# A change to a kernel

A Trainium2 kernel in raw Bass. Each change is traced through the code before it is run; then its result is given, and at the end why.

## The inputs

The reference program's inputs, by name, type and shape:

~~~text
L0_attn_x: float32 [8, 256, 128]
L0_attn_Wq: float32 [512, 128]
L0_attn_Wk: float32 [512, 128]
L0_attn_Wv: float32 [1024, 128]
L0_attn_Wg: float32 [1024, 128]
L0_attn_Wo: float32 [128, 1024]
L0_attn_gn_weight: float32 [1024]
L0_attn_gn_bias: float32 [1024]
L0_ffn_ln1_g: float32 [128]
L0_ffn_ln1_b: float32 [128]
L0_ffn_w_qkv: float32 [128, 384]
L0_ffn_b_qkv: float32 [384]
L0_ffn_w_o: float32 [128, 128]
L0_ffn_b_o: float32 [128]
L0_ffn_ln2_g: float32 [128]
L0_ffn_ln2_b: float32 [128]
L0_ffn_gate_w: float32 [128, 8]
L0_ffn_gate_b: float32 [8]
L0_ffn_W1: float32 [8, 128, 512]
L0_ffn_b1: float32 [8, 512]
L0_ffn_W2: float32 [8, 512, 128]
L0_ffn_b2: float32 [8, 128]
~~~

## The kernel

This version passes the check below. Parts that the changes do not touch are left out, as marked.

~~~python
from contextlib import ExitStack
import numpy as np
import concourse.bass as bass
from concourse import mybir
F32 = mybir.dt.float32
F32R = mybir.dt.float32r
U32 = mybir.dt.uint32
ALU = mybir.AluOpType
ACT = mybir.ActivationFunctionType
AX = mybir.AxisListType
P = 128
SEQ = 256
D = 128
CT = 4
CH = CT * P
CB = CH // SEQ
EPS = 1e-5
HA, DK = 16, 8
GA = 4
E, FT = 8, 4
HR, DR = 8, 64
# ... lines 22 to 24 left out
        self.sem, self.per = sem, per
    def __call__(self, n, k):
        return n * self.per + k
def constants(NT):
# ... lines 29 to 43 left out
    mask = np.zeros((P, 2), np.float32)
# ... lines 45 to 47 left out
    return {
        "c_ident": np.eye(P, dtype=np.float32), "c_cos": cos, "c_sin": sin,
        "c_decay": dec.astype(np.float32).reshape(P, HR * 3 * P),
        "c_iota": np.tile(np.arange(E, dtype=np.float32), (P, 1)), "c_mask": mask,
    }
def build(nc, a, out):
    x_d = a["L0_attn_x"]
    NTOK = x_d.shape[0] * x_d.shape[1]
    NT = NTOK // P
    NCH = NTOK // CH
    ctx = ExitStack()
    scope = [ctx]
    with ctx:
        def sb(name, shape, dt=F32):
            return scope[0].enter_context(nc.sbuf_tensor(name, shape, dt))
        def sg(name, per):
            return Signal(ctx.enter_context(nc.semaphore(name)), per)
        x_sb = sb("x_sb", [P, NT, D])
        w1 = sb("w1", [P, E, FT * P])
        w2 = sb("w2", [P, E, FT, D])
        wqkv = sb("wqkv", [P, 3 * D])
        wqp = sb("wqp", [P, GA, 4, 4, DK])
        wkp = sb("wkp", [P, GA, 4, 4, DK])
        wo = sb("wo", [P, D])
        gate_w = sb("gate_w", [P, E])
        b2 = sb("b2", [E, D])
        bqkv = sb("bqkv", [1, 3 * D])
        bqp = sb("bqp", [1, 2, GA, 4, 4, DK])
        one1 = sb("one1", [1, 1])
        bqk = sb("bqk", [P, 2, GA])
        bv_bc = sb("bv_bc", [P, D])
        bo_bc = sb("bo_bc", [P, D])
        gb_bc = sb("gb_bc", [P, E])
        vec_rows = sb("vec_rows", [52, P])
        vec = sb("vec", [P, 52])
        ident = sb("ident", [P, P])
# ... lines 84 to 86 left out
        iota = sb("iota", [P, E])
        mask = sb("mask", [P, 2])
# ... lines 89 to 92 left out
        rwo = sb("rwo", [P, HR, D])
        mhalf = sb("mhalf", [P, CT])
        B1, GNW, GNB, G1, L1B, G2, L2B = 0, 32, 40, 48, 49, 50, 51
        vaug = sb("vaug", [P, CT, HA, 32])
# ... lines 97 to 102 left out
        z = sb("z", [P, CT, D])
        ffn_only = ExitStack()
        scope[0] = ffn_only
        xn = sb("xn", [P, CT, D])
        hT = sb("hT", [P, CH])
        tqk = sb("tqk", [P, 2, CH])
        hi = sb("hi", [P, 2, CH], F32R)
        qp = sb("qp", [P, GA, CH], F32R)
        kp = sb("kp", [P, GA, CH], F32R)
        qm = sb("qm", [P, 2, SEQ], F32R)
        pt = sb("pt", [P, 2, 2, 2 * SEQ])
        ou = sb("ou", [P, 2, SEQ])
        rec = sb("rec", [P, 2, 2, 4])
        o_tm = sb("o_tm", [P, CT, D])
        oT = sb("oT", [P, CH])
        x1 = sb("x1", [P, CT, D])
# ... lines 119 to 125 stand in the diff
        tix = sb("tix", [P, CT, 8], U32)
        tif = sb("tif", [P, CT, 2])
        dv = sb("dv", [P, CT])
        ev = sb("ev", [P, CT])
        den = sb("den", [P, CT])
        gw1 = sb("gw1", [P, CT])
# ... lines 132 to 137 stand in the diff
        tmp = sb("tmp", [P, 2, CH])
        ffn_only.close()
        scope[0] = ctx
        zT = sb("zT", [P, CH])
        ra = sb("ra", [P, 2, CH])
        rb = sb("rb", [P, 2, CH])
        qr = sb("qr", [P, 4, CH])
        kr = sb("kr", [P, 4, CH])
        vr = sb("vr", [P, CT, HR * P])
        th = sb("th", [P, 2, CH])
        sgT = sb("sgT", [P, HR, CH])
# ... lines 149 to 153 left out
        on = sb("on", [P, 2, SEQ])
        yT = sb("yT", [P, HR, CH])
        ps = ctx.enter_context(nc.psum_tensor("ps", [P, 8, 512], F32))
        ld = {k: ctx.enter_context(nc.semaphore("ld_" + k)) for k in ("x", "w", "r", "moe")}
        zeroed = sg("zeroed", 0)
        spread = sg("spread", 0)
        vec_ps = sg("vec_ps", 0)
        vec_sb = sg("vec_sb", 0)
        rw_ps = sg("rw_ps", 0)
        rw_sb = sg("rw_sb", 0)
        rot_w = sg("rot_w", 0)
# ... lines 165 to 172 stand in the diff
            chain=1 + 16 * 3).items()}
        stored = ctx.enter_context(nc.semaphore("stored"))
        passed = ctx.enter_context(nc.semaphore("passed"))
        x_flat = x_sb[:].rearrange("p n d -> p (n d)")
        x_tok = x_d.rearrange("b (t p) d -> p (b t) d", p=P)
        out_tok = out.rearrange("b (t p) d -> p (b t) d", p=P)
        NLD_W, NLD_MOE, NLD_R = 17, 3, 8
        block = ctx.enter_context(nc.Block())
# ... lines 181 to 198 stand in the diff
            e.wait_ge(sig.sem, sig(n, k))
            e.sem_inc(passed)
        @block.sync
        def _(e):
            e.dma_start(x_sb[:], x_tok).then_inc(ld["x"], 16)
            for dst, src in (
                (ident[:], a["c_ident"]), (wqkv[:], a["L0_ffn_w_qkv"]),
                (bqkv[:], a["L0_ffn_b_qkv"].unsqueeze(0)),
# ... lines 207 to 209 left out
                (vec_rows[G1:G1 + 1, :], a["L0_ffn_ln1_g"].unsqueeze(0)),
                (vec_rows[L1B:L1B + 1, :], a["L0_ffn_ln1_b"].unsqueeze(0)),
                (vec_rows[G2:G2 + 1, :], a["L0_ffn_ln2_g"].unsqueeze(0)),
                (vec_rows[L2B:L2B + 1, :], a["L0_ffn_ln2_b"].unsqueeze(0)),
                (mask[:], a["c_mask"]), (iota[:], a["c_iota"]),
                (bv_bc[:], a["L0_ffn_b_qkv"][2 * D:3 * D].partition_broadcast(P)),
                (bo_bc[:], a["L0_ffn_b_o"].partition_broadcast(P)),
                (gb_bc[:], a["L0_ffn_gate_b"].partition_broadcast(P)),
                (wo[:], a["L0_ffn_w_o"]), (gate_w[:], a["L0_ffn_gate_w"]),
            ):
                e.dma_start(dst, src).then_inc(ld["w"], 16)
            e.dma_start(w1[:], a["L0_ffn_W1"].rearrange("e d f -> d e f")).then_inc(ld["moe"], 16)
            e.dma_start(w2[:], a["L0_ffn_W2"].rearrange("e (k f) d -> f e k d", f=P)).then_inc(ld["moe"], 16)
            e.dma_start(b2[:], a["L0_ffn_b2"]).then_inc(ld["moe"], 16)
# ... lines 224 to 230 left out
            with e.Fori(0, NCH) as c:
                wait(e, f["x_done"], c + NCH, 1)
                e.dma_start(out_tok[:, bass.ds(c * CT, CT), :], x_sb[:, bass.ds(c * CT, CT), :]).then_inc(stored, 16)
            e.wait_ge(stored, 16 * NCH)
        def rsqrt_chain(e, steps, chain, n, k0, last):
            for i, ins in enumerate(steps):
                if i:
                    wait_alone(e, chain, n, k0 + i)
                done = ins()
                if i + 1 < len(steps):
                    done.then_inc(chain.sem, 1)
            done.then_inc(last.sem, 1)
        def pool_tt(e, o, a0, a1, op):
            return lambda: e.tensor_tensor(o, a0, a1, op)
        def pool_ve(e, o, v):
            return lambda: e.tensor_scalar(o, v, 1.0, EPS, ALU.mult, ALU.add)
        class PoolFfn:
            @staticmethod
            def pre(e, n, c):
                wait_alone(e, f["stat"], n, 8)
                rsqrt_chain(e, [
                    pool_ve(e, ln_t[:, 0, :], mv[:, :, 1]),
                    pool_tt(e, r1[:], ln_t[:, 0, :], mhalf[:], ALU.pow),
                    pool_tt(e, ln_t[:, 1, :], r1[:], r1[:], ALU.mult),
                    pool_tt(e, ln_t[:, 2, :], ln_t[:, 1, :], mv[:, :, 1], ALU.mult),
                    pool_ve(e, ln_t[:, 3, :], ln_t[:, 2, :]),
# ... lines 257 to 297 stand in the diff
                pool_ve(e, ln_t[:, 0, :], mv[:, :, 1]),
                pool_tt(e, r1[:], ln_t[:, 0, :], mhalf[:], ALU.pow)], r["chain"], n, 0, r["rstd"])
            for i in range(8):
                wait(e, r["rab"], n, 2 * i + 2)
                e.tensor_tensor((kr if i % 2 else qr)[:, i // 2, :], ra[:, i % 2, :], rb[:, i % 2, :], ALU.add).then_inc(r["rot"].sem, 1)
            def gated(u):
                wait(e, r["on"], n, u + 1)
                h, lo = u % HR, u // HR * SEQ
                e.tensor_tensor(yT[:, h, lo:lo + SEQ], on[:, u % 2, :], sgT[:, h, lo:lo + SEQ], ALU.mult).then_inc(r["yT"].sem, 1)
            wait(e, r["sgT"], n, 8)
            for u in range(16):
# ... lines 309 to 312 left out
                rsqrt_chain(e, [
                    pool_ve(e, ors[:, b, 0, :], omv[:, b, :, 1]),
                    pool_tt(e, ors[:, b, 1, :], ors[:, b, 0, :], mhalf[:, 0:2], ALU.pow),
                    lambda: e.tensor_tensor(ors[:, b, 2, :], ors[:, b, 1, :], omv[:, b, :, 0], ALU.mult),
                    lambda: e.tensor_scalar(ors[:, b, 3, :], ors[:, b, 2, :], -1.0, 1.0, ALU.mult, ALU.mult)], r["chain"], n, 1 + 3 * u, r["ors"])
# ... lines 318 to 321 left out
        def _(e):
            e.memset(mhalf[:], -0.5).then_inc(zeroed.sem, 1)
            e.memset(vaug[:], 0.0).then_inc(zeroed.sem, 1)
            e.memset(msp[:], 0.0).then_inc(zeroed.sem, 1)
            e.wait_ge(zeroed.sem, 3)
            e.memset(vaug[:, :, :, DK:DK + 1], 1.0).then_inc(zeroed.sem, 1)
            e.wait_ge(ld["w"], 16 * NLD_W)
            run_ffn(e, PoolFfn, 0)
            with e.Fori(0, NCH) as c:
                pool_ret(e, c)
            run_ffn(e, PoolFfn, 1)
# ... lines 333 to 338 left out
        class DveFfn:
            @staticmethod
            def stats(e, n, c):
                norm_stats(e, n, lambda t: x_flat[:, bass.ds((c * CT + t) * D, D)], st, mv, f["stat"])
            @staticmethod
            def rows(e, n, c):
                wait(e, f["stat"], n, 8)
                wait(e, f["rstd"], n, 1)
                for t in range(CT):
                    e.tensor_scalar(z[:, t, :], x_flat[:, bass.ds((c * CT + t) * D, D)], mv[:, t, 0:1], r12[:, t:t + 1],
                                    ALU.subtract, ALU.mult).then_inc(f["z"].sem, 1)
            @staticmethod
            def pre(e, n, c):
                DveFfn.stats(e, n, c)
                DveFfn.rows(e, n, c)
            @staticmethod
            def weigh(e, n, s):
                bb, g = divmod(s, GA)
                wait(e, f["oqp"], n, s + 1)
                o = ps[:, 5, 0:SEQ].rearrange("p (q j k) -> p q j k", q=2, k=32)
                e.reciprocal(rec[:, s % 2, :, :], o[:, :, :, DK]).then_inc(f["rec"].sem, 1)
                wait(e, f["rec"], n, s + 1)
                e.tensor_tensor(o_tm[:, 2 * bb:2 * bb + 2, 32 * g:32 * g + 32].rearrange("p q (j k) -> p q j k", k=DK), o[:, :, :, 0:DK],
                                rec[:, s % 2, :, :].unsqueeze(3).broadcast_to([P, 2, 4, DK]), ALU.mult).then_inc(f["o_tm"].sem, 1)
            @staticmethod
            def biggest(e, n, s):
                for pr in range(2):
                    wait(e, f["s_ps"], n, 2 * s + pr + 1)
# ... lines 367 to 387 stand in the diff
                    e.tensor_tensor(qm[:, s % 2, :], ps[:, 5, 0:SEQ], qp[:, g, bb * SEQ:(bb + 1) * SEQ].bitcast(F32), ALU.add).then_inc(f["qm"].sem, 1)
                    if ahead and s == 5:
                        DveFfn.stats(e, n + 1, c + 1)
                    if ahead and s == 6:
# ... lines 392 to 443 stand in the diff
                for t in range(CT):
                    e.max(top[:, t, :], lg[:, t, :]).then_inc(f["top"].sem, 1)
                wait(e, f["top"], n, 4)
                e.tensor_tensor(dv[:], top[:, :, 1], top[:, :, 0], ALU.subtract).then_inc(f["dv"].sem, 1)
                for t in range(CT):
# ... lines 449 to 456 stand in the diff
                e.tensor_tensor(gw2[:], ev[:], gw1[:], ALU.mult).then_inc(f["gw"].sem, 1)
                wait(e, f["gw"], n, 3)
                wait(e, f["dv"], n, 2)
                for t in range(CT):
# ... lines 461 to 472 stand in the diff
            norm_stats(e, n, x_tile, st, mv, r["stat"])
            wait(e, r["stat"], n, 8)
            wait(e, r["rstd"], n, 1)
            for t in range(CT):
                e.tensor_scalar(z[:, t, :], x_tile(t), mv[:, t, 0:1], r1[:, t:t + 1], ALU.subtract, ALU.mult).then_inc(r["z"].sem, 1)
            for i in range(8):
                for k, (table, dst) in enumerate(((cos, ra), (sin, rb))):
                    m = 2 * i + k
                    wait(e, r["qkp"], n, m + 1)
                    if i >= 2:
                        wait(e, r["rot"], n, i - 1)
                    e.tensor_tensor(dst[:, i % 2, :].rearrange("p (b t) -> p b t", b=CB), ps[:, m % 8, :].rearrange("p (b t) -> p b t", b=CB),
                                    table[:].unsqueeze(1).broadcast_to([P, CB, SEQ]), ALU.mult).then_inc(r["rab"].sem, 1)
            for i in range(8):
                wait(e, r["th"], n, i + 1)
                e.scalar_tensor_tensor(sgT[:, i, :], th[:, i % 2, :], 1.0, ps[:, i, :], ALU.add, ALU.mult).then_inc(r["sgT"].sem, 1)
# ... lines 489 to 498 left out
            for u in range(16):
# ... lines 500 to 502 left out
                e.tensor_tensor(sc[:, u % 2, :], ps[:, u % 2, 0:3 * P], decay[:, u % HR, :], ALU.mult).then_inc(r["sc"].sem, 1)
# ... lines 504 to 507 left out
            xc = x_flat[:, bass.ds(c * CH, CH)]
            e.tensor_tensor(xc, ps[:, 6, :], xc, ALU.add).then_inc(r["x_done"].sem, 1)
        @block.vector
        def _(e):
            e.memset(wqp[:], 0.0).then_inc(spread.sem, 1)
            e.memset(wkp[:], 0.0).then_inc(spread.sem, 1)
# ... lines 514 to 517 left out
            for k, wp in enumerate((wqp, wkp)):
                for part in range(3):
                    e.tensor_copy(wp[:, :, :, part, :], wqkv[:, k * D:(k + 1) * D].rearrange("p (g j k) -> p g j k", g=GA, k=DK)).then_inc(spread.sem, 1)
                    e.tensor_copy(bqp[:, k, :, :, part, :], bqkv[:, k * D:(k + 1) * D].rearrange("p (g j k) -> p g j k", g=GA, k=DK)).then_inc(spread.sem, 1)
# ... lines 522 to 525 left out
            run_ffn(e, DveFfn, 0)
            e.wait_ge(f["x_done"].sem, NCH)
# ... lines 528 to 531 left out
            e.tensor_scalar(dst[:, :, 0, :], src[:, :, 1, :], -1.0, None, ALU.mult).then_inc(rot_w.sem, 1)
            e.tensor_copy(dst[:, :, 1, :], src[:, :, 0, :]).then_inc(rot_w.sem, 1)
            with e.Fori(0, NCH) as c:
                dve_ret(e, c, c)
            e.wait_ge(r["x_done"].sem, NCH)
            run_ffn(e, DveFfn, 1)
        class ActFfn:
            @staticmethod
            def pre(e, n, c):
                pass
            @staticmethod
            def evac_out(e, n, s):
# ... lines 544 to 546 left out
                e.activation(ou[:, s % 2, :], ps[:, 4, 0:SEQ], ACT.Identity).then_inc(f["ou"].sem, 1)
            @staticmethod
            def hidden(e, n, piece):
                x, k = divmod(piece, 4)
                if x == E:
                    return
                wait(e, f["zps"], n, piece + 1)
                if k == 0 and x >= 2:
                    wait(e, f["outp"], n, x - 1)
# ... lines 556 to 572 stand in the diff
                    if s:
# ... lines 574 to 608 stand in the diff
            def experts(e, n, c):
                for piece in range(PIECES):
                    ActFfn.hidden(e, n, piece)
        def act_ret(e, n):
            wait(e, r["zTp"], n, 1)
            e.activation(zT[:], ps[:, 7, :], ACT.Identity).then_inc(r["zT"].sem, 1)
            for i in range(8):
                wait(e, r["vp"], n, i + 1)
                e.activation(vr[:, i // 2, (i % 2) * 512:(i % 2 + 1) * 512], ps[:, i, :], ACT.Identity).then_inc(r["vr"].sem, 1)
            for i in range(8):
# ... lines 619 to 621 left out
                e.activation(th[:, i % 2, :], ps[:, i, :], ACT.Tanh, scale=0.5).then_inc(r["th"].sem, 1)
            def affine(u):
# ... lines 624 to 627 left out
                e.activation(on[:, u % 2, :], ps[:, 4 + u % 2, 0:SEQ], ACT.Identity, scale=vec[:, GNW + h:GNW + h + 1],
                             bias=vec[:, GNB + h:GNB + h + 1]).then_inc(r["on"].sem, 1)
            for u in range(16):
# ... lines 631 to 634 left out
                for q in range(2):
                    e.activation(oh[:, b, q, :], ps[:, 2 + b, q * P:(q + 1) * P], ACT.Identity, scale=ors[:, b, 1, q:q + 1],
                                 bias=ors[:, b, 3, q:q + 1]).then_inc(r["oh"].sem, 1)
# ... lines 638 to 641 left out
        def _(e):
            e.wait_ge(vec_ps.sem, 2)
            e.activation(vec[:], ps[:, 0, 0:52], ACT.Identity).then_inc(vec_sb.sem, 1)
            e.activation(bqk[:], ps[:, 1, 0:8].rearrange("p (k g) -> p k g", k=2), ACT.Identity).then_inc(vec_sb.sem, 1)
            e.wait_ge(vec_sb.sem, 2)
            run_ffn(e, ActFfn, 0)
            for i in range(8):
                e.wait_ge(rw_ps.sem, i + 1)
                if i < 6:
                    e.activation(rw[:, 4 * i:4 * i + 4, :], ps[:, i, :].rearrange("p (k o) -> p k o", k=4), ACT.Identity).then_inc(rw_sb.sem, 1)
                else:
                    e.activation(rwo[:, 4 * (i - 6):4 * (i - 6) + 4, :], ps[:, i, :].rearrange("p (k o) -> p k o", k=4), ACT.Identity, scale=0.5).then_inc(rw_sb.sem, 1)
            with e.Fori(0, NCH) as c:
                act_ret(e, c)
            run_ffn(e, ActFfn, 1)
        def transposes(e, dst, src, sig):
            for t in range(CT):
                last = e.transpose(dst(t), src(t), ident[:])
            last.then_inc(sig.sem, 1)
        class PeFfn:
            @staticmethod
            def pre(e, n, c):
                pass
            @staticmethod
            def scores(e, n, s, pr):
# ... lines 667 to 669 left out
                if u == 0:
                    wait(e, f["pack"], n, 8)
                else:
                    wait(e, f["smax"], n, u)
                for q in range(2):
                    for jj in range(2):
                        j = 32 * (2 * pr + jj)
                        last = e.matmul(ps[:, jj, q * SEQ:(q + 1) * SEQ], qp[j:j + 32, g, lo + q * P:lo + (q + 1) * P],
                                        kp[j:j + 32, g, lo:lo + SEQ], start=True, stop=True)
                last.then_inc(f["s_ps"].sem, 1)
            @staticmethod
            def scores_t(e, n, s, pr):
# ... lines 682 to 688 left out
                for q in range(2):
                    for jj in range(2):
                        j = 32 * (2 * pr + jj)
                        last = e.matmul(ps[:, 2 + jj, q * SEQ:(q + 1) * SEQ], kp[j:j + 32, g, lo + q * P:lo + (q + 1) * P],
                                        qm[j:j + 32, s % 2, :], start=True, stop=True)
                last.then_inc(f["st_ps"].sem, 1)
            @staticmethod
            def values(e, n, s, pr):
                bb, g = divmod(s, GA)
                u = 2 * s + pr
                if u == 0:
                    wait(e, f["vaug"], n, 1)
# ... lines 701 to 703 left out
                for jj in range(2):
                    j = 2 * pr + jj
                    for k in range(2):
                        last = e.matmul(ps[32 * j:32 * j + 32, 4, 0:SEQ], vaug[:, 2 * bb + k, 4 * g + j, :], pt[:, u % 2, jj, k * SEQ:(k + 1) * SEQ],
                                        start=(k == 0), stop=(k == 1), tile_position=(0, 32 * j))
                last.then_inc(f["pv"].sem, 1)
            @staticmethod
            def out_t(e, n, s):
                wait(e, f["ou"], n, s + 1)
                if s == 7:
                    wait(e, f["o_tm"], n, 7)
                for q in range(2):
                    last = e.transpose(ps[:, 5, q * P:(q + 1) * P], ou[:, s % 2, q * P:(q + 1) * P], ident[:])
                last.then_inc(f["oqp"].sem, 1)
            @staticmethod
# ... lines 719 to 725 stand in the diff
                    if k == 0:
# ... lines 727 to 732 stand in the diff
                    if k == 3:
# ... lines 734 to 747 stand in the diff
                        wait(e, f["o_tm"], n, s - 1)
                    for q in range(2):
                        last = e.transpose(ps[:, 5, q * P:(q + 1) * P], msp[:, s % 2, q, :], ident[:])
                    last.then_inc(f["mTp"].sem, 1)
                    if s < 7:
                        PeFfn.scores(e, n, s + 1, 0)
                    fill(1)
                    PeFfn.scores_t(e, n, s, 0)
                    if s:
                        PeFfn.values(e, n, s - 1, 1)
                    if s < 7:
# ... lines 759 to 824 stand in the diff
                    PeFfn.expert_piece(e, n, piece)
        def pe_ret(e, n):
            wait(e, r["z"], n, 4)
            transposes(e, lambda t: ps[:, 7, t * P:(t + 1) * P], lambda t: z[:, t, :], r["zTp"])
            wait(e, r["zT"], n, 1)
            for m in range(16):
                hp, k = divmod(m, 4)
                if m >= 8:
                    wait(e, r["rab"], n, m - 7)
                w = (rrot if k % 2 else rw)[:, hp + 4 * (k // 2), :]
                e.matmul(ps[:, m % 8, :], w, zT[:], start=True, stop=True).then_inc(r["qkp"].sem, 1)
            for i in range(8):
                wait(e, r["rab"], n, 9 + i)
                t, half = divmod(i, 2)
                w = rw[:, 8 + 4 * half:12 + 4 * half, :].rearrange("p k o -> p (k o)")
# ... lines 840 to 865 left out
            def normed_t(u):
                b = u % 2
                wait(e, r["oh"], n, 2 * u + 2)
                if u >= 2:
                    wait(e, r["on"], n, u - 1)
                for q in range(2):
                    last = e.transpose(ps[:, 4 + b, q * P:(q + 1) * P], oh[:, b, q, :], ident[:])
                last.then_inc(r["ohTp"].sem, 1)
# ... lines 874 to 881 left out
            for t in range(CT):
                for h in range(HR):
                    last = e.matmul(ps[:, 6, t * D:(t + 1) * D], yT[:, h, t * P:(t + 1) * P], rwo[:, h, :], start=(h == 0), stop=(h == HR - 1))
            last.then_inc(r["wop"].sem, 1)
        @block.tensor
        def _(e):
            e.wait_ge(ld["w"], 16 * NLD_W)
            e.transpose(ps[:, 0, 0:52], vec_rows[:], ident[0:52, 0:52]).then_inc(vec_ps.sem, 1)
            e.wait_ge(spread.sem, 17)
            for k in range(2):
                for g in range(GA):
                    last = e.matmul(ps[:, 1, 4 * k + g:4 * k + g + 1], bqp[:, k, g, :, :, :].rearrange("p j a k -> p (j a k)"), one1[:], start=True, stop=True)
            last.then_inc(vec_ps.sem, 1)
# ... lines 895 to 898 left out
            e.wait_ge(f["x_done"].sem, NCH)
            for i in range(8):
                for k in range(4):
                    src = ret_in[:, 4 * i + k, :] if i < 6 else wo_in[:, (4 * (i - 6) + k) * P:(4 * (i - 6) + k + 1) * P]
                    last = e.transpose(ps[:, i, k * P:(k + 1) * P], src, ident[:])
                last.then_inc(rw_ps.sem, 1)
# ... lines 905 to 922 left out
~~~

## The check

Each version is built for the chip and then run in the instruction-level simulator with its race detector on. The run must end, and the outputs must be finite and agree with the reference within bounds. A version can fail by a data race, a semaphore race, a deadlock, NaN or inf, wrong values, a read of memory that it has not written, or a refusal by the build. The simulator fills memory that was never written with NaN and refuses most reads of bytes that still belong to an earlier tile.

## Change 1, to the kernel above

~~~diff
--- before.py
+++ after.py
@@ -119,7 +119,7 @@
         st2 = sb("st2", [P, CT, 6])
         mv2 = sb("mv2", [P, CT, 2])
         r2 = sb("r2", [P, CT])
-        z2 = sb("z2", [P, CT, D])
+        h2n = sb("h2n", [P, CH])
         h2T = sb("h2T", [P, CH])
         lg = sb("lg", [P, CT, E])
         top = sb("top", [P, CT, 8])
@@ -132,6 +132,7 @@
         gw2 = sb("gw2", [P, CT])
         ew_a = sb("ew_a", [P, CT, E])
         ew_b = sb("ew_b", [P, CT, E])
+        ewn = sb("ewn", [P, CT, E])
         ew = sb("ew", [P, CT, E])
         ewT = sb("ewT", [E, CH])
         hid = sb("hid", [P, 2, FT, CH])
@@ -165,8 +166,8 @@
         f = {k: sg("f_" + k, v) for k, v in dict(
             stat=8, rstd=1, xn=4, z=4, xnb=1, hTp=1, hT=1, qkp=8, tqk=8, hi=8, pack=8, vps=1, vaug=1,
             s_ps=16, smax=16, mTp=8, qm=8, st_ps=16, pexp=16, pv=16, ou=8, oqp=8, rec=8, o_tm=8, oTp=1, oT=1,
-            x1p=1, x1=1, stat2=8, rstd2=1, z2=4, h2Tp=1, h2T=1, lgp=1, lg=1, top=4, tix=4, dv=2, ev=1, gw=3, ewab=8,
-            ew=1, ewTp=1, ewT=1, b2p=1, acc0=1, zps=32, hid=32, outp=8, tmp=8, acc=8, x_done=1, chain=6, chain2=1).items()}
+            x1p=1, x1=1, stat2=8, rstd2=1, z2=4, h2Tp=1, h2n=1, h2T=1, lgp=1, lg=1, top=4, tix=4, dv=2, ev=1, gw=3, ewab=8,
+            ewn=1, ew=1, ewTp=1, ewT=1, half=1, b2p=1, acc0=1, zps=32, hid=32, outp=8, tmp=8, acc=7, x_done=1, chain=6, chain2=1).items()}
         r = {k: sg("r_" + k, v) for k, v in dict(
             stat=8, rstd=1, z=4, zTp=1, zT=1, qkp=16, rab=16, rot=8, vp=8, vr=8, gp=8, th=8, sgT=8,
             scp=16, sc=16, op=16, ost=32, omv=32, ors=16, oh=32, ohTp=16, on=16, yT=16, wop=1, x_done=1,
@@ -181,18 +182,29 @@
         def run_ffn(e, eng, rnd):
             n0 = rnd * NCH
             eng.pre(e, n0, 0)
-            eng.turn(e, n0 - 1, -1, False, True)
+            eng.turn(e, n0 - 1, -1, False, True, False)
             eng.steps(e, n0, 0, False, True)
-            eng.turn(e, n0, 0, True, True)
+            eng.turn(e, n0, 0, True, True, False)
             with e.Fori(1, NCH - 1) as c:
                 eng.steps(e, c + n0, c, True, True)
-                eng.turn(e, c + n0, c, True, True)
+                eng.turn(e, c + n0, c, True, True, True)
             last = n0 + NCH - 1
             eng.steps(e, last, NCH - 1, True, False)
-            eng.turn(e, last, NCH - 1, True, False)
+            eng.turn(e, last, NCH - 1, True, False, True)
             eng.experts(e, last, NCH - 1)
         PIECES = 4 * (E + 1)
-        FILL = (5, 5, 5, 5, 4, 4, 4, 4)
+        START, FILL = 2, 3
+        REST = START + 8 * FILL
+        def filler(first, on, do):
+            piece = first
+            def fill(many):
+                nonlocal piece
+                for _ in range(many if on else 0):
+                    do(piece)
+                    piece += 1
+            return fill
+        def finishes(piece):
+            return piece >= 4 and piece % 4 == 3
         def wait(e, sig, n, k):
             e.wait_ge(sig.sem, sig(n, k))
         def wait_alone(e, sig, n, k):
@@ -257,41 +269,39 @@
                     pool_tt(e, ln_t[:, 4, :], ln_t[:, 3, :], mhalf[:], ALU.pow),
                     pool_tt(e, r12[:], r1[:], ln_t[:, 4, :], ALU.mult)], f["chain"], n, 0, f["rstd"])
             @staticmethod
-            def turn(e, n, c, tail, head):
-                def high(i):
-                    if i >= 2:
-                        wait(e, f["pack"], n + 1, i - 1)
-                    wait_alone(e, f["tqk"], n + 1, i + 1)
-                    e.tensor_copy(hi[:, i % 2, :], tqk[:, i % 2, :]).then_inc(f["hi"].sem, 1)
-                for i in range(4 if head else 0):
-                    high(i)
+            def turn(e, n, c, tail, head, moe):
+                fill = filler(REST, moe, lambda piece: PoolFfn.piece(e, n - 1, c - 1, piece))
+                fill(3)
                 if tail:
                     wait_alone(e, f["stat2"], n, 8)
                     rsqrt_chain(e, [
                         pool_ve(e, ln_t[:, 5, :], mv2[:, :, 1]),
                         pool_tt(e, r2[:], ln_t[:, 5, :], mhalf[:], ALU.pow)], f["chain2"], n, 0, f["rstd2"])
+                fill(3)
                 if head:
-                    for i in range(4, 8):
-                        high(i)
                     wait(e, f["xn"], n + 1, 4)
                     e.tensor_tensor(xn[:], xn[:], bo_bc[:].unsqueeze(1).broadcast_to([P, CT, D]), ALU.add).then_inc(f["xnb"].sem, 1)
-            @staticmethod
-            def add(e, n, x):
+                fill(PIECES - REST - 6)
+            @staticmethod
+            def piece(e, n, c, piece):
+                if not finishes(piece):
+                    return
+                x = piece // 4 - 1
                 wait(e, f["tmp"], n, x + 1)
-                wait(e, f["acc"] if x else f["acc0"], n, x or 1)
-                e.tensor_tensor(x1[:].rearrange("p t d -> p (t d)"), x1[:].rearrange("p t d -> p (t d)"), tmp[:, x % 2, :], ALU.add).then_inc(f["acc"].sem, 1)
+                wait_alone(e, f["acc"] if x else f["acc0"], n, x or 1)
+                xc = x_flat[:, bass.ds(c * CH, CH)]
+                e.tensor_tensor(xc, xc, tmp[:, x % 2, :], ALU.add).then_inc((f["acc"] if x < E - 1 else f["x_done"]).sem, 1)
             @staticmethod
             def steps(e, n, c, moe, ahead):
-                for x in range(5 if moe else 0):
-                    PoolFfn.add(e, n - 1, x)
+                fill = filler(0, moe, lambda piece: PoolFfn.piece(e, n - 1, c - 1, piece))
+                fill(START + 6 * FILL)
                 if ahead:
                     PoolFfn.pre(e, n + 1, c + 1)
-                for x in range(5, E if moe else 0):
-                    PoolFfn.add(e, n - 1, x)
+                fill(2 * FILL)
             @staticmethod
             def experts(e, n, c):
-                for x in range(E):
-                    PoolFfn.add(e, n, x)
+                for piece in range(PIECES):
+                    PoolFfn.piece(e, n, c, piece)
         def pool_ret(e, n):
             wait_alone(e, r["stat"], n, 8)
             rsqrt_chain(e, [
@@ -367,21 +377,22 @@
                     e.tensor_reduce(msp[:, s % 2, :, 64 * pr + AUG:64 * pr + AUG + 33:32].rearrange("p q j -> p j q"),
                                     ps[:, 0:2, :].rearrange("p j (q k) -> p j q k", q=2), AX.X, ALU.max, negate=True).then_inc(f["smax"].sem, 1)
             @staticmethod
-            def weight_expert(e, n, x):
+            def piece(e, n, piece):
+                if not finishes(piece):
+                    return
+                x = piece // 4 - 1
                 wait(e, f["outp"], n, x + 1)
-                if x >= 2:
-                    wait(e, f["acc"], n, x - 1)
+                if x == 0:
+                    wait(e, f["ew"], n, 1)
+                if x:
+                    wait(e, f["acc"], n, max(x - 1, 1))
                 e.tensor_tensor(tmp[:, x % 2, :].rearrange("p (t d) -> p t d", d=D), ps[:, 7, :].rearrange("p (t d) -> p t d", d=D),
                                 ew[:, :, x:x + 1].broadcast_to([P, CT, D]), ALU.mult).then_inc(f["tmp"].sem, 1)
             @staticmethod
-            def update(e, n, c):
-                wait(e, f["acc"], n, 8)
-                xc = x_flat[:, bass.ds(c * CH, CH)]
-                e.scalar_tensor_tensor(xc, x1[:].rearrange("p t d -> p (t d)"), 0.5, xc, ALU.mult, ALU.add).then_inc(f["x_done"].sem, 1)
-            @staticmethod
             def steps(e, n, c, moe, ahead):
+                fill = filler(0, moe, lambda piece: DveFfn.piece(e, n - 1, piece))
                 DveFfn.biggest(e, n, 0)
-                piece = 0
+                fill(START)
                 for s in range(8):
                     bb, g = divmod(s, GA)
                     wait(e, f["mTp"], n, s + 1)
@@ -392,52 +403,73 @@
                         DveFfn.rows(e, n + 1, c + 1)
                     if s < 7:
                         DveFfn.biggest(e, n, s + 1)
-                    for i in range(FILL[s]):
-                        if s and i == FILL[s] - 1:
-                            DveFfn.weigh(e, n, s - 1)
-                        if moe and piece >= 4 and piece % 4 == 3:
-                            DveFfn.weight_expert(e, n - 1, piece // 4 - 1)
-                        piece += 1
-                if moe:
-                    DveFfn.update(e, n - 1, c - 1)
-            @staticmethod
-            def turn(e, n, c, tail, head):
-                def pack(i):
-                    wait(e, f["hi"], n + 1, i + 1)
-                    e.scalar_tensor_tensor((kp if i % 2 else qp)[:, i // 2, :], hi[:, i % 2, :], mask[:, i % 2:i % 2 + 1], tqk[:, i % 2, :],
-                                           ALU.mult, ALU.add).then_inc(f["pack"].sem, 1)
+                    fill(FILL - 1)
+                    if s:
+                        DveFfn.weigh(e, n, s - 1)
+                    fill(1)
+            @staticmethod
+            def turn(e, n, c, tail, head, moe):
+                fill = filler(REST, moe, lambda piece: DveFfn.piece(e, n - 1, piece))
+                def pack(*groups):
+                    for i in groups if head else ():
+                        wait(e, f["hi"], n + 1, i + 1)
+                        wait(e, f["tqk"], n + 1, i + 1)
+                        e.scalar_tensor_tensor((kp if i % 2 else qp)[:, i // 2, :], hi[:, i % 2, :], mask[:, i % 2:i % 2 + 1], tqk[:, i % 2, :],
+                                               ALU.mult, ALU.add).then_inc(f["pack"].sem, 1)
+                xc = x_flat[:, bass.ds(c * CH, CH)] if tail else None
+                x1c = x1[:].rearrange("p t d -> p (t d)")
                 if tail:
                     DveFfn.weigh(e, n, 7)
-                for i in range(4 if head else 0):
-                    pack(i)
+                fill(1)
+                if head:
+                    wait(e, f["vps"], n + 1, 1)
+                    e.tensor_tensor(vaug[:, :, :, 0:DK], ps[:, 2, :].rearrange("p (t h k) -> p t h k", t=CT, k=DK),
+                                    bv_bc[:].rearrange("p (h k) -> p h k", k=DK).unsqueeze(1).broadcast_to([P, CT, HA, DK]), ALU.add).then_inc(f["vaug"].sem, 1)
                 if tail:
                     wait(e, f["x1p"], n, 1)
                     wait(e, f["xnb"], n, 1)
-                    e.tensor_tensor(x1[:].rearrange("p t d -> p (t d)"), ps[:, 4, :], xn[:].rearrange("p t d -> p (t d)"), ALU.add).then_inc(f["x1"].sem, 1)
+                    e.tensor_tensor(x1c, ps[:, 4, :], xn[:].rearrange("p t d -> p (t d)"), ALU.add).then_inc(f["x1"].sem, 1)
                     wait(e, f["x1"], n, 1)
                     norm_stats(e, n, lambda t: x1[:, t, :], st2, mv2, f["stat2"])
+                pack(0, 1)
+                fill(2)
+                if tail:
                     wait(e, f["stat2"], n, 8)
                     wait(e, f["rstd2"], n, 1)
                     for t in range(CT):
-                        e.tensor_scalar(z2[:, t, :], x1[:, t, :], mv2[:, t, 0:1], r2[:, t:t + 1], ALU.subtract, ALU.mult).then_inc(f["z2"].sem, 1)
-                for i in range(4, 8 if head else 0):
-                    pack(i)
+                        e.tensor_scalar(o_tm[:, t, :], x1[:, t, :], mv2[:, t, 0:1], r2[:, t:t + 1], ALU.subtract, ALU.mult).then_inc(f["z2"].sem, 1)
+                pack(2, 3)
+                fill(1)
+                if tail:
+                    e.scalar_tensor_tensor(xc, x1c, 0.5, xc, ALU.mult, ALU.add).then_inc(f["half"].sem, 1)
+                pack(4)
+                if tail:
+                    DveFfn.choose(e, n)
+                fill(2)
+                pack(5)
                 if tail:
                     DveFfn.route(e, n)
+                pack(6, 7)
                 if head:
-                    wait(e, f["vps"], n + 1, 1)
-                    e.tensor_tensor(vaug[:, :, :, 0:DK], ps[:, 7, :].rearrange("p (t h k) -> p t h k", t=CT, k=DK),
-                                    bv_bc[:].rearrange("p (h k) -> p h k", k=DK).unsqueeze(1).broadcast_to([P, CT, HA, DK]), ALU.add).then_inc(f["vaug"].sem, 1)
                     DveFfn.residual(e, n + 1, c + 1)
+                fill(3)
                 if tail:
                     wait(e, f["b2p"], n, 1)
-                    e.tensor_tensor(x1[:].rearrange("p t d -> p (t d)"), x1[:].rearrange("p t d -> p (t d)"), ps[:, 4, :], ALU.add).then_inc(f["acc0"].sem, 1)
+                    wait(e, f["half"], n, 1)
+                    e.tensor_tensor(xc, xc, ps[:, 4, :], ALU.add).then_inc(f["acc0"].sem, 1)
+                fill(PIECES - REST - 9)
+                if tail:
+                    wait(e, f["ewn"], n, 1)
+                    if moe:
+                        wait(e, f["acc"], n - 1, E - 1)
+                        wait_alone(e, f["tmp"], n - 1, E)
+                    e.tensor_copy(ew[:], ewn[:]).then_inc(f["ew"].sem, 1)
             @staticmethod
             def residual(e, n, c):
                 for t in range(CT):
                     e.tensor_scalar(xn[:, t, :], x_flat[:, bass.ds((c * CT + t) * D, D)], mv[:, t, 0:1], r1[:, t:t + 1], ALU.subtract, ALU.mult).then_inc(f["xn"].sem, 1)
             @staticmethod
-            def route(e, n):
+            def choose(e, n):
                 wait(e, f["lgp"], n, 1)
                 e.tensor_tensor(lg[:], ps[:, 4, 0:CT * E].rearrange("p (t x) -> p t x", x=E), gb_bc[:].unsqueeze(1).broadcast_to([P, CT, E]), ALU.add).then_inc(f["lg"].sem, 1)
                 wait_alone(e, f["lg"], n, 1)
@@ -449,8 +481,10 @@
                     e.max_index(tix[:, t, :], top[:, t, :], lg[:, t, :]).then_inc(f["tix"].sem, 1)
                 wait(e, f["tix"], n, 4)
                 e.tensor_copy(tif[:], tix[:, :, 0:2]).then_inc(f["dv"].sem, 1)
+            @staticmethod
+            def route(e, n):
                 wait(e, f["ev"], n, 1)
-                e.tensor_scalar(den[:], ev[:], 1.0, None, ALU.add).then_inc(f["gw"].sem, 1)
+                e.tensor_scalar(den[:], ev[:], 2.0, 2.0, ALU.mult, ALU.add).then_inc(f["gw"].sem, 1)
                 wait(e, f["gw"], n, 1)
                 e.reciprocal(gw1[:], den[:]).then_inc(f["gw"].sem, 1)
                 wait(e, f["gw"], n, 2)
@@ -461,12 +495,11 @@
                     e.tensor_scalar(ew_a[:, t, :], iota[:], tif[:, t, 0:1], gw1[:, t:t + 1], ALU.is_equal, ALU.mult).then_inc(f["ewab"].sem, 1)
                     e.tensor_scalar(ew_b[:, t, :], iota[:], tif[:, t, 1:2], gw2[:, t:t + 1], ALU.is_equal, ALU.mult).then_inc(f["ewab"].sem, 1)
                 wait(e, f["ewab"], n, 8)
-                e.tensor_tensor(ew[:], ew_a[:], ew_b[:], ALU.add).then_inc(f["ew"].sem, 1)
+                e.tensor_tensor(ewn[:], ew_a[:], ew_b[:], ALU.add).then_inc(f["ewn"].sem, 1)
             @staticmethod
             def experts(e, n, c):
-                for x in range(E):
-                    DveFfn.weight_expert(e, n, x)
-                DveFfn.update(e, n, c)
+                for piece in range(PIECES):
+                    DveFfn.piece(e, n, piece)
         def dve_ret(e, n, c):
             def x_tile(t):
                 return x_flat[:, bass.ds((c * CT + t) * D, D)]
@@ -556,17 +589,13 @@
                 e.activation(hid[:, x % 2, k, :], ps[:, 6, :], ACT.Relu, bias=vec[:, B1 + piece:B1 + piece + 1]).then_inc(f["hid"].sem, 1)
             @staticmethod
             def steps(e, n, c, moe, ahead):
-                piece = 0
-                def fill(many):
-                    nonlocal piece
-                    for _ in range(many if moe else 0):
-                        ActFfn.hidden(e, n - 1, piece)
-                        piece += 1
+                fill = filler(0, moe, lambda piece: ActFfn.hidden(e, n - 1, piece))
                 def grown(u):
                     wait(e, f["st_ps"], n, u + 1)
                     if u >= 2:
                         wait(e, f["pv"], n, u - 1)
                     e.activation(pt[:, u % 2, :, :], ps[:, 2:4, :], ACT.Exp, scale=float(DK) ** -0.5).then_inc(f["pexp"].sem, 1)
+                fill(START)
                 for s in range(8):
                     fill(1)
                     grown(2 * s)
@@ -574,35 +603,43 @@
                         ActFfn.evac_out(e, n, s - 1)
                     fill(1)
                     grown(2 * s + 1)
-                    fill(FILL[s] - 2)
+                    fill(FILL - 2)
                 ActFfn.evac_out(e, n, 7)
             @staticmethod
-            def turn(e, n, c, tail, head):
-                def query_key(i):
-                    wait(e, f["qkp"], n + 1, i + 1)
-                    if i >= 2:
-                        wait(e, f["pack"], n + 1, i - 1)
-                    e.activation(tqk[:, i % 2, :], ps[:, i % 4, :], ACT.Identity, bias=bqk[:, i % 2, i // 2:i // 2 + 1]).then_inc(f["tqk"].sem, 1)
+            def turn(e, n, c, tail, head, moe):
+                fill = filler(REST, moe, lambda piece: ActFfn.hidden(e, n - 1, piece))
+                def query_key(*groups):
+                    for i in groups if head else ():
+                        wait(e, f["qkp"], n + 1, i + 1)
+                        if i >= 2:
+                            wait(e, f["pack"], n + 1, i - 1)
+                        e.activation(hi[:, i % 2, :], ps[:, i % 4, :], ACT.Identity, bias=bqk[:, i % 2, i // 2:i // 2 + 1]).then_inc(f["hi"].sem, 1)
+                        e.activation(tqk[:, i % 2, :], ps[:, i % 4, :], ACT.Identity, bias=bqk[:, i % 2, i // 2:i // 2 + 1]).then_inc(f["tqk"].sem, 1)
                 if head:
                     wait(e, f["hTp"], n + 1, 1)
-                    e.activation(hT[:], ps[:, 6, :], ACT.Identity, scale=vec[:, G1:G1 + 1], bias=vec[:, L1B:L1B + 1]).then_inc(f["hT"].sem, 1)
-                    query_key(0)
-                    query_key(1)
+                    e.activation(hT[:], ps[:, 3, :], ACT.Identity, scale=vec[:, G1:G1 + 1], bias=vec[:, L1B:L1B + 1]).then_inc(f["hT"].sem, 1)
+                fill(1)
                 if tail:
                     wait(e, f["oTp"], n, 1)
                     e.activation(oT[:], ps[:, 5, :], ACT.Identity).then_inc(f["oT"].sem, 1)
-                if head:
-                    for i in range(2, 6):
-                        query_key(i)
+                query_key(0, 1)
+                fill(2)
+                query_key(2, 3)
+                fill(1)
                 if tail:
                     wait(e, f["h2Tp"], n, 1)
-                    e.activation(h2T[:], ps[:, 5, :], ACT.Identity, scale=vec[:, G2:G2 + 1], bias=vec[:, L2B:L2B + 1]).then_inc(f["h2T"].sem, 1)
-                if head:
-                    query_key(6)
-                    query_key(7)
+                    e.activation(h2n[:], ps[:, 5, :], ACT.Identity, scale=vec[:, G2:G2 + 1], bias=vec[:, L2B:L2B + 1]).then_inc(f["h2n"].sem, 1)
+                query_key(4)
+                fill(1)
                 if tail:
                     wait(e, f["dv"], n, 1)
                     e.activation(ev[:], dv[:], ACT.Exp).then_inc(f["ev"].sem, 1)
+                fill(1)
+                if tail:
+                    wait(e, f["h2n"], n, 1)
+                    e.activation(h2T[:], h2n[:], ACT.Identity).then_inc(f["h2T"].sem, 1)
+                query_key(5, 6, 7)
+                if tail:
                     wait(e, f["ewTp"], n, 1)
                     e.activation(ewT[:], ps[0:E, 5, :], ACT.Identity).then_inc(f["ewT"].sem, 1)
             @staticmethod
@@ -719,7 +756,9 @@
             def expert_piece(e, n, piece):
                 x, k = divmod(piece, 4)
                 if x < E:
-                    if piece:
+                    if piece == 0:
+                        wait(e, f["h2T"], n, 1)
+                    else:
                         wait(e, f["hid"], n, piece)
                     e.matmul(ps[:, 6, :], w1[:, x, k * P:(k + 1) * P], h2T[:], start=True, stop=True).then_inc(f["zps"].sem, 1)
                 if x:
@@ -727,6 +766,8 @@
                         wait(e, f["hid"], n, FT * x)
                         if x >= 2:
                             wait(e, f["tmp"], n, x - 1)
+                        else:
+                            wait(e, f["ew"], n, 1)
                     for i in range(FT):
                         last = e.matmul(ps[:, 7, k * D:(k + 1) * D], hid[:, (x - 1) % 2, i, k * P:(k + 1) * P], w2[:, x - 1, i, :],
                                         start=(i == 0), stop=(i == FT - 1))
@@ -734,14 +775,11 @@
                         last.then_inc(f["outp"].sem, 1)
             @staticmethod
             def steps(e, n, c, moe, ahead):
-                piece = 0
-                def fill(many):
-                    nonlocal piece
-                    for _ in range(many if moe else 0):
-                        PeFfn.expert_piece(e, n - 1, piece)
-                        piece += 1
+                fill = filler(0, moe, lambda piece: PeFfn.expert_piece(e, n - 1, piece))
                 PeFfn.scores(e, n, 0, 0)
+                fill(1)
                 PeFfn.scores(e, n, 0, 1)
+                fill(START - 1)
                 for s in range(8):
                     wait(e, f["smax"], n, 2 * s + 2)
                     if s >= 2:
@@ -759,66 +797,75 @@
                         PeFfn.scores(e, n, s + 1, 1)
                     fill(1)
                     PeFfn.scores_t(e, n, s, 1)
-                    fill(FILL[s] - 3)
+                    fill(FILL - 3)
                     PeFfn.values(e, n, s, 0)
                     if s:
                         PeFfn.out_t(e, n, s - 1)
                     fill(1)
                 PeFfn.values(e, n, 7, 1)
             @staticmethod
-            def turn(e, n, c, tail, head):
-                def query_key(i):
-                    if i >= 4:
-                        wait(e, f["tqk"], n + 1, i - 3)
-                    wp = (wkp if i % 2 else wqp)[:, i // 2, :, :, :].rearrange("p j a k -> p (j a k)")
-                    e.matmul(ps[:, i % 4, :], wp, hT[:], start=True, stop=True).then_inc(f["qkp"].sem, 1)
+            def turn(e, n, c, tail, head, moe):
+                fill = filler(REST, moe, lambda piece: PeFfn.expert_piece(e, n - 1, piece))
+                def query_key(*groups):
+                    for i in groups if head else ():
+                        if i == 2:
+                            wait(e, f["vaug"], n + 1, 1)
+                        if i >= 4:
+                            wait(e, f["tqk"], n + 1, i - 3)
+                        wp = (wkp if i % 2 else wqp)[:, i // 2, :, :, :].rearrange("p j a k -> p (j a k)")
+                        e.matmul(ps[:, i % 4, :], wp, hT[:], start=True, stop=True).then_inc(f["qkp"].sem, 1)
+                if head:
+                    wait(e, f["z"], n + 1, 4)
+                    transposes(e, lambda t: ps[:, 3, t * P:(t + 1) * P], lambda t: z[:, t, :], f["hTp"])
+                fill(1)
                 if tail:
                     PeFfn.out_t(e, n, 7)
                 if head:
-                    wait(e, f["z"], n + 1, 4)
-                    transposes(e, lambda t: ps[:, 6, t * P:(t + 1) * P], lambda t: z[:, t, :], f["hTp"])
                     wait(e, f["hT"], n + 1, 1)
-                    query_key(0)
-                    query_key(1)
+                    for t in range(CT):
+                        last = e.matmul(ps[:, 2, t * D:(t + 1) * D], hT[:, t * P:(t + 1) * P], wqkv[:, 2 * D:], start=True, stop=True)
+                    last.then_inc(f["vps"].sem, 1)
                 if tail:
                     wait(e, f["o_tm"], n, 8)
                     transposes(e, lambda t: ps[:, 5, t * P:(t + 1) * P], lambda t: o_tm[:, t, :], f["oTp"])
-                if head:
-                    query_key(2)
-                    query_key(3)
+                query_key(0)
                 if tail:
                     wait(e, f["oT"], n, 1)
                     for t in range(CT):
                         last = e.matmul(ps[:, 4, t * D:(t + 1) * D], oT[:, t * P:(t + 1) * P], wo[:], start=True, stop=True)
                     last.then_inc(f["x1p"].sem, 1)
-                if head:
-                    query_key(4)
-                    query_key(5)
+                query_key(1)
+                fill(2)
+                query_key(2, 3)
+                fill(1)
                 if tail:
                     wait(e, f["z2"], n, 4)
-                    transposes(e, lambda t: ps[:, 5, t * P:(t + 1) * P], lambda t: z2[:, t, :], f["h2Tp"])
-                if head:
-                    query_key(6)
-                    query_key(7)
-                if tail:
-                    wait(e, f["h2T"], n, 1)
+                    transposes(e, lambda t: ps[:, 5, t * P:(t + 1) * P], lambda t: o_tm[:, t, :], f["h2Tp"])
+                query_key(4)
+                if tail:
+                    wait(e, f["h2n"], n, 1)
                     for t in range(CT):
-                        last = e.matmul(ps[:, 4, t * E:(t + 1) * E], h2T[:, t * P:(t + 1) * P], gate_w[:], start=True, stop=True)
+                        last = e.matmul(ps[:, 4, t * E:(t + 1) * E], h2n[:, t * P:(t + 1) * P], gate_w[:], start=True, stop=True)
                     last.then_inc(f["lgp"].sem, 1)
-                if head:
+                fill(2)
+                query_key(5)
+                fill(1)
+                query_key(6)
+                fill(1)
+                query_key(7)
+                if tail:
+                    wait(e, f["ewn"], n, 1)
                     for t in range(CT):
-                        last = e.matmul(ps[:, 7, t * D:(t + 1) * D], hT[:, t * P:(t + 1) * P], wqkv[:, 2 * D:], start=True, stop=True)
-                    last.then_inc(f["vps"].sem, 1)
-                if tail:
-                    wait(e, f["ew"], n, 1)
-                    for t in range(CT):
-                        last = e.transpose(ps[0:E, 5, t * P:(t + 1) * P], ew[:, t, :], ident[:])
+                        last = e.transpose(ps[0:E, 5, t * P:(t + 1) * P], ewn[:, t, :], ident[:])
                     last.then_inc(f["ewTp"].sem, 1)
+                fill(1)
+                if tail:
                     wait(e, f["ewT"], n, 1)
                     e.wait_ge(ld["moe"], 16 * NLD_MOE)
                     for t in range(CT):
                         last = e.matmul(ps[:, 4, t * D:(t + 1) * D], ewT[:, t * P:(t + 1) * P], b2[:], start=True, stop=True)
                     last.then_inc(f["b2p"].sem, 1)
+                fill(PIECES - REST - 9)
             @staticmethod
             def experts(e, n, c):
                 for piece in range(PIECES):
~~~

### Trace

1. Hunks in order.
 - Buffers: `z2` becomes `h2n` (2048 B per partition either way); `ewn` is added (128 B).
 - Semaphores: `h2n`, `ewn` and `half` are added; `acc` goes from 8 to 7 per chunk.
 - `run_ffn`, `START`, `FILL`, `REST`, `filler`: ten expert pieces move into `turn`.
 - Pool: the `hi` copies are dropped; expert adds go into `x_flat`; the last one signals `x_done`.
 - Vector: `piece`, `turn`, `choose`, `route`, doubled `den`, `ew` copied from `ewn`; `z2` data goes into `o_tm`.
 - Scalar: writes both `hi` and `tqk`; reads bank 3 for `hT`; writes `h2n`, then `h2T`.
 - Tensor: `hTp` goes to bank 3, `vps` to bank 2; new waits on `h2T`, `ew` and `vaug`.

2. Do the piece counts agree? `REST` = 2 + 24 = 26 and `PIECES` = 36.
 - Steps: Tensor does 1 + 1 + 8·(1+1+0+1) = 26, Scalar 2 + 24, Vector 2 + 8·(2+1), Pool 20 + 6.
 - Turn: Tensor does 1+2+1+2+1+1+1+1 = 10, Vector 1+2+1+2+3+1 = 10, Pool 3+3+4 = 10. Scalar does 1+2+1+1+1 = 6, pieces 26..31, and 32..35 return at `x == E`. All agree.

3. Can steps lock up? At step s, Tensor issues pieces 2+3s, 3+3s and 4+3s around `scores_t`.
 - Scalar takes the same pieces before, between and after its `grown` calls. Each Tensor piece waits for `hid` of the piece before, which Scalar has already passed.
 - Piece 4x waits for `tmp` x-1, made at Vector piece 4x-1. If 4x = 3+3s, Vector first needs `biggest(s+1)`, whose `scores(s+1, 1)` precedes piece 3+3s on Tensor.
 - Pool must finish 20 pieces before `pre`. Vector finishes piece 19 at the end of s=5, and `rows` waits for `rstd` at s=6. The count fits exactly.

4. Can a middle turn lock up? Tensor: `hTp`, piece 26 (needs `hid` 26, done in steps), `out_t(7)`, `vps` after `hT`, `oTp` after `o_tm` 8, group 0, `x1p` after `oT`, group 1, pieces 27 and 28.
 - Piece 28 needs `hid` 28 (Scalar piece 27, after groups 0 and 1) and `tmp` 6 (Vector piece 27, after x1 statistics and `pack(0, 1)`).
 - Vector piece 27 needs `outp` 6, from Tensor piece 27, and `acc` 4, already 5. Pool's first `fill(3)` needs only `tmp` 6, then gives `rstd2`, for which Vector waits after its piece 28.
 - Groups 2 and 3 need `vaug`; Scalar needs `pack` 1 and 2. Group 4 needs `tqk` 1; Scalar needs `pack` 3.

5. The turn's second half: `h2n` leads to `lgp`, then `choose`, `dv`, `ev`, Scalar piece 31 and `hid` 32.
 - Tensor pieces 30 and 31 need `hid` 30 and 31, which Scalar gives before and just after `query_key(4)`. Piece 32 needs `hid` 32 and `tmp` 7; Vector piece 31 follows `choose` with `outp` 7 and `acc` 5.
 - Groups 5, 6 and 7 need `pack` 4, 5 and 6 in turn; `pack(5)` precedes `route`, and `pack(6, 7)` follows it without needing later Vector work.
 - `ewTp` and `ewT` lead to `b2p`; then Tensor piece 35 gives `outp` 8. Vector piece 35 needs `acc` 6, already met. Without a head (last chunk) the work of chunk n+1 drops out with its waits and signals, and no wait that remains needs one of those signals. No cycle appears.

6. Is `h2T` overwritten while chunk n-1 still multiplies with it? Scalar writes it after piece 31, whose `wait(e, f["zps"], n, piece + 1)` reaches 32 for n-1, so the last W1 product is complete. Tensor piece 0 waits for `h2T` n. The gate matmul reads `h2n`, under its own wait.

7. Which reader last held each PSUM bank?
 - Bank 3: the last exponentials; the order reaches the `hTp` write through `pv` and `ou` waits only for earlier units, and the `pexp` wait of `values(7, 1)` sits in left-out lines 701-703. The old turn's groups 2 and 3 wrote banks 2 and 3 only after `o_tm` 8.
 - Correction to that doubt: unit 15's `pt` is read by `values(7, 1)` itself, so a wait on `pexp` 16 must stand there for the passing code to read written data. The bank is free.
 - Bank 2: `vps`, then group 2 behind `vaug`. Banks 0 and 1: behind `smax` 16. Bank 3, group 3: behind `hT`.
 - Bank 4: `x1p` after `ou` 8; `lgp` after `z2` 4, later than the x1 read; `b2p` after `ewn`, later than the logits read. The next `values` follows `qm`, which Vector issues after `acc0`.
 - Bank 5: `h2Tp` after `oT`, `ewTp` after `h2n`, next use after `ewT`. Bank 6: piece 32 waited for `hid` 32 directly. Bank 7: expert 0 output waits for `ew` n, which Vector gives after `tmp` n-1, 8.

8. Groups 4 to 7 wait only for `tqk`, yet `hi` reads the same bank. Is that read covered? Scalar issues `hi` first and `tqk` second. The Trainium skill's PSUM page calls the ScalarE queue strict FIFO, so the second activation's completion stands behind the first. This is the thinnest ordering in the change; Vector waits for both signals where it reads the data.

9. `tmp` reuse: expert 0 of n writes slot 0, last read by add 6 of n-1; Vector waited for `acc` n-1, 7 before `ew`. Expert 1 waits for `acc` n, 1, after Pool's add 7 of n-1 on the same partitions. Expert 2 waits for `acc` 1, expert 3 for 2. Both slots hold.

10. `ew` and `ewn`: the copy waits for `ewn` and for all eight products of n-1. `ewn` is next written after Vector has waited for `b2p`, later than Tensor's transpose. In round 1's first turn `moe` is False, but Vector has waited for `x_done` = NCH.

11. `o_tm` as z2: the write follows `x1p`, hence the `oTp` read; the next `weigh` follows `oqp` n+1, later than `h2Tp`. `x1` is written by Vector alone and no longer by Pool.

12. Values: the old result was x + 0.5·(x1 + b2 term + sum). Now `half` adds 0.5·x1, and `den` = 2·ev + 2 halves both gates, so b2 and expert terms are halved too. `hi` is the same biased value written as F32R; the pack formula is unchanged. Adds 0..6 give seven `acc`, add 7 gives `x_done`, and add 7 waits for `acc` 7. The counts match `acc=7`.

13. First use and legality: Pool touches only SBUF, at chunk c-1 of `x_flat`, an index form used before on Vector. `vaug` is written earlier in the turn, but after `rows` waited for `rstd`, which Pool issues behind its memsets. `hi` from PSUM to SBUF is an ordinary activation. Growth is 128 B, so no space sum is needed.

14. Weighing: no cycle, stale buffer or wrong factor was found. The riskiest new access is the `hi` activation's read of banks 0..3 before the next group's matmul; `wait(e, f["tqk"], n + 1, i - 3)` closes it through Scalar's in-order queue. A pass is the forecast, with a data race as the remaining doubt.

Verdict before the run: it passes the check (chance of passing: 82 in 100).

### Result

The version passed the check.

## Why change 1 passed

A near version failed with a data race:

~~~text
PsumBankConflict: PSUM bank conflict (core 0): PE WRITE(ps) and the earlier DVE READ(ps) both use PSUM bank 7, partitions 0-31, and nothing orders them: the earlier instruction is DVE instruction #456 and engine PE is only synchronized with DVE instructions through #454.
Prior Instruction I-1914 : DVE TensorTensor wait:S[f_acc]>=20 out=[dt.float32@tmp_set+512:[[1024, 128], [1, 512]]] in=[dt.float32@ps_set+3584:[[4096, 128], [1, 512]], dt.float32@ew_set+7:[[32, 128], [8, 4], [0, 128]]] op=AluOpType.mult  update:S[f_tmp]++1
[cut]
~~~

From that version to this one:

~~~diff
--- before.py
+++ after.py
@@ -767,4 +767,6 @@
                         if x >= 2:
                             wait(e, f["tmp"], n, x - 1)
+                        else:
+                            wait(e, f["ew"], n, 1)
                     for i in range(FT):
                         last = e.matmul(ps[:, 7, k * D:(k + 1) * D], hid[:, (x - 1) % 2, i, k * P:(k + 1) * P], w2[:, x - 1, i, :],
~~~

The riskiest place is the hand-over of PSUM bank 7 between chunks. The change moves pieces 26 to 35 into `turn`, so Vector's product for the old chunk's expert 7 comes at the end of the turn. Tensor's piece 4 then overwrites bank 7 for the new chunk.

The `else: wait(e, f["ew"], n, 1)` orders them. Vector increments `ew` only after `wait_alone(e, f["tmp"], n - 1, E)`, so that bank read is complete.

The near version lacks exactly this wait. Its message names a DVE multiply with `ew_set+7` and `f_acc>=20`. With seven increments per chunk, 20 = 2·7 + 6, so this is expert 7 of chunk 2. Tensor was synchronized only through DVE instruction #454, not #456.

The likely site is the last chunk, where `turn` is followed by `experts`. Elsewhere `steps` puts `smax` waits before piece 4, and Vector issues that work after the turn.

In the earlier kernel all old products preceded Vector's turn, and Tensor waited for `z2` before its `vps` write to bank 7.

The deciding rule is in the message and the Trainium skill's PSUM page: two engines' accesses to one bank and quadrant must be ordered. That page says an overlap raises an error on the chip; this kernel was not run there.

The trace in hindsight. The forecast was right. The deciding reason is the end of step 7: expert 0's output "waits for `ew` n, which Vector gives after `tmp` n-1, 8". It does not single out the last chunk, where no `smax` wait helps.

Step 4 is slightly false: Pool's first fill "needs only `tmp` 6". Its expert 5 add also waits for `acc` 5, which Pool's own expert 4 add supplied, so no cycle follows.

Step 7 infers the bank 3 wait from left-out lines. Step 14 ranks the `hi` read as riskiest, while the near run broke at bank 7. The pass settles the `hi`, bank 3 and deadlock doubts for the simulator, not for the chip.

To carry over. When work on a shared PSUM bank moves to the end of a turn, check the next chunk's first write on every path, including the last chunk's path that skips the steps whose waits cover it elsewhere.
